# A change to a kernel

A Trainium2 kernel in raw Bass. Each change is traced through the code before it is run; then its result is given, and at the end why.

## The inputs

From the reference program:

~~~python
kernel_name = 'mk_metaformer_d1_conv_nchw128_r2_22f4ad'
~~~

The reference program's inputs, by name, type and shape:

~~~text
x: float32 [32, 64, 56, 56]
L0_conv_weight: float32 [64, 64, 3, 3]
L0_conv_gamma: float32 [64]
L0_conv_beta: float32 [64]
L0_conv_bn_mean: float32 [64]
L0_conv_bn_var: float32 [64]
L0_ffn_sigma: float32 [16]
L0_ffn_phi: float32 [2048, 16]
L0_ffn_M_u: float32 [4, 3, 64, 64]
L0_ffn_M_phi_plus: float32 [4, 16, 64, 64]
L0_ffn_M_phi_minus: float32 [4, 16, 64, 64]
L0_ffn_log_weights: float32 [4]
L0_ffn_gumbel: float32 [4]
~~~

## The kernel

This version passes the check below. Parts that the changes do not touch are left out, as marked.

~~~python
from contextlib import ExitStack
import numpy as np
import concourse.bass as bass
from concourse import mybir
F32 = mybir.dt.float32
BF16 = mybir.dt.bfloat16
F16 = mybir.dt.float16
I32 = mybir.dt.int32
ALU = mybir.AluOpType
ACT = mybir.ActivationFunctionType
AX = mybir.AxisListType.X
NIMG, CH, HGT, WID = 32, 64, 56, 56
TOK = HGT * WID
NBR = 4
# ... lines 15 to 17 left out
NA = 32
NB = TOK // NA
NSLOT = 64
NALPHA = 32
NROW = 2 * NSLOT
NUNIT = NSLOT // 2
NF = 2 * NALPHA
# ... lines 25 to 33 stand in the diff
ACH = 4
NTOK = NA // ACH
HALF = NTOK // 2
# ... lines 37 to 39 left out
ROWS_A = (NBR - 1) * NK
ROWS_B = NK
M_COLS = CH * CH
M_PIECES = ((0, 0, ROWS_A, 0), (1, 0, ROWS_B, ROWS_A), (1, KI, ROWS_B, ROWS_A))
# ... lines 44 to 51 left out
def constants():
# ... lines 53 to 62 left out
    fwd = np.zeros((NUNIT, 2, 2, NA, 2, 2, NALPHA))
    inv = np.zeros((NUNIT, 2, 2, 2, NALPHA, NA))
    for s in range(NSLOT):
# ... lines 66 to 83 left out
            g[1, 0, 0] = (-1.0) ** a[:, 0] / NFFT
        x = np.array([[re_re, re_im], [im_re, im_im]])
# ... lines 86 to 95 stand in the diff
    mask_col = mask.reshape(NB, NMASK * NBR)
# ... lines 97 to 107 stand in the diff
    return {k: np.ascontiguousarray(v, dtype=np.float32) for k, v in out.items()}
def rsqrt_guess(nc, link, y, v, t):
    link(nc.vector.tensor_scalar(t.bitcast(I32), v.bitcast(I32), 1, None, ALU.logical_shift_right))
    link(nc.vector.tensor_scalar(y.bitcast(I32), t.bitcast(I32), -1.0, float(RSQRT_MAGIC), ALU.mult, ALU.add))
# ... lines 112 to 115 left out
    for _ in range(NEWTON):
# ... lines 117 to 120 left out
    for _ in range(NEWTON):
# ... lines 122 to 127 left out
def two_by_two(eng, count, body, last_apart=0):
    body(0, 0, 1)
    body(1, 1, 1)
    with eng.Fori(1, (count - last_apart) // 2) as h:
        body(2 * h, 0, h + 1)
        body(2 * h + 1, 1, h + 1)
    for n in range(count - last_apart, count):
        body(n, n % 2, n // 2 + 1)
def known(n, *values):
    return isinstance(n, int) and n in values
def after_wait(eng, sem):
    eng.sem_inc(sem, 1)
def is_first(n):
    return known(n, 0)
def prepare(nc, d, keep):
    with ExitStack() as own:
        def sb(name, shape, dt=F32):
            return own.enter_context(nc.sbuf_tensor(name, shape, dt))
        def sem(name):
            return own.enter_context(nc.semaphore(name))
# ... lines 148 to 150 left out
        mix = sb("mix", [128, 64])
# ... lines 152 to 156 left out
        mask_rs = sb("mask_rs", [128, NMASK, NB])
        sgn_a = sb("sgn_a", [KI, NA])
# ... lines 159 to 166 stand in the diff
        loaded = {n: sem("loaded_" + n) for n in ("conv", "bn", "mix", "mask", "step1", "phi", "const", "sel")}
        zeroed, signed, turned = sem("zeroed"), sem("signed"), sem("turned")
        pow_done, exp_in, exp_done = sem("pow_done"), sem("exp_in"), sem("exp_done")
        step, filt_ready, filt_dft, filt_saved, filt_stored = (
            sem(n) for n in ("prep_step", "filt_ready", "filt_dft", "filt_saved", "filt_stored"))
        block = own.enter_context(nc.Block())
        @block.sync
        def _(sp):
            sp.dma_start(sig[:, 0, :], d["sigma"].partition_broadcast(KI)).then_inc(loaded["phi"], 16)
            sp.dma_start(phi[:], d["phi"].rearrange("(b a) k -> b a k", a=NA)).then_inc(loaded["phi"], 16)
            sp.dma_start(sgn_a[:], d["c_sign_a"]).then_inc(loaded["phi"], 16)
            sp.dma_start(s1[:], d["c_step1"]).then_inc(loaded["step1"], 16)
            for h in range(2):
                half = slice(CH * h, CH * h + CH)
                sp.dma_start(w_raw[half, :], d["weight"].rearrange("o i h w -> o (i h w)")).then_inc(loaded["conv"], 16)
                for n, name in enumerate(("gamma", "beta", "bn_mean", "bn_var")):
                    sp.dma_start(bn[half, n:n + 1], d[name].rearrange("(o a) -> o a", a=1)).then_inc(loaded["bn"], 16)
            sp.dma_start(keep["ident"][:], d["c_ident"]).then_inc(loaded["const"], 16)
# ... lines 185 to 190 stand in the diff
            for t, at, rows, of in M_PIECES:
                sp.dma_start(select[t][at:at + rows, :], d["c_select"][of:of + rows, :]).then_inc(loaded["sel"], 16)
                sp.dma_start(branch[t][at:at + rows, :], d["c_branch"][of:of + rows, :]).then_inc(loaded["sel"], 16)
            x_pairs = d["x"].rearrange("(q i) c h w -> q (i c) (h w)", i=2)
# ... lines 195 to 201 stand in the diff
                    if i < NBR - 1:
                        sp.dma_start(keep["m_raw"][0][rows, :], m).then_inc(keep["m_loaded"], 16)
# ... lines 204 to 207 left out
            sp.wait_ge(filt_stored, 16)
        @block.gpsimd
        def _(pool):
# ... lines 211 to 217 left out
        def _(act):
            act.wait_ge(loaded["conv"], 32)
            act.wait_ge(step, 1)
            for h in range(2):
                half = slice(CH * h, CH * h + CH)
# ... lines 223 to 227 left out
        def _(pe):
# ... lines 229 to 235 left out
            for t in range(9):
                mm = nc.tensor.transpose(p_w[:, t // 4, 128 * (t % 4):128 * (t % 4) + 128], w_diag[:, t, :],
# ... lines 238 to 240 left out
        def _(dve):
            n = [0]
            def link(ins):
                n[0] += 1
                ins.then_inc(step, 1)
                dve.wait_ge(step, n[0])
# ... lines 247 to 259 left out
            dve.wait_ge(loaded["conv"], 32)
# ... lines 261 to 265 left out
                                                ALU.mult, ALU.mult))
            link(nc.vector.tensor_tensor(bn[:, 10:11], bn[:, 2:3], bn[:, 9:10], ALU.mult))
# ... lines 268 to 275 stand in the diff
            dve.wait_ge(loaded["mix"], 32)
            link(nc.vector.tensor_tensor(mix[:, 8:12], mix[:, 0:4], mix[:, 4:8], ALU.add))
            link(nc.vector.tensor_reduce(mix[:, 16:17], mix[:, 8:12], AX, ALU.max))
            nc.vector.tensor_scalar(mix[:, 12:16], mix[:, 8:12], mix[:, 16:17], None, ALU.subtract).then_inc(exp_in, 1)
# ... lines 280 to 296 left out
            for i in range(NBR):
# ... lines 298 to 301 left out
                else:
                    link(nc.vector.scalar_tensor_tensor(mask_cs[:], mc, hard[0:NB, i:i + 1], mask_cs[:],
                                                        ALU.mult, ALU.add))
                    link(nc.vector.scalar_tensor_tensor(mask_rs[:], mask_row[:, :, i, :], hard[:, i:i + 1], mask_rs[:],
                                                        ALU.mult, ALU.add))
# ... lines 307 to 313 stand in the diff
                link(nc.vector.tensor_reduce(w_row, branch[t][p, :], AX, ALU.add))
                link(nc.vector.tensor_scalar(keep["select"][t][p, :], select[t][p, :], w_row, None, ALU.mult))
def norm_and_convolve(nc, d, keep):
    with ExitStack() as own:
        def sb(name, shape, dt=F32):
            return own.enter_context(nc.sbuf_tensor(name, shape, dt))
        def sem(name):
            return own.enter_context(nc.semaphore(name))
# ... lines 322 to 334 left out
        p_conv = own.enter_context(nc.psum_tensor("p_conv", [128, 2, 512], F32))
        p_xt = own.enter_context(nc.psum_tensor("p_xt", [128, 2, 512], F32))
        p_rt = own.enter_context(nc.psum_tensor("p_rt", [128, 2, 512], F32))
# ... lines 338 to 346 left out
        sp_turn = sem("sp_turn")
# ... lines 348 to 350 left out
        def _(sp):
            def load(q, slot):
                sp.dma_start(x_in[slot][:], x_pairs[q]).then_inc(x_loaded[slot], 16)
# ... lines 354 to 358 left out
            def body(q, slot, use):
# ... lines 360 to 376 left out
        def _(pe):
# ... lines 378 to 396 left out
            def turn(q, c):
# ... lines 398 to 401 left out
                for j in range(ACH):
                    a = ACH * c + j
                    mm = nc.tensor.transpose(p_rt[0:NB, c % 2, 128 * j:128 * j + 128], conv_y[:, a:TOK:NA],
                                             keep["ident"][:])
                mm.then_inc(rt_ready, 1)
            def body(q, slot, use):
# ... lines 408 to 411 left out
                for c in range(NTOK):
# ... lines 413 to 415 left out
                    for j in range(ACH):
                        a = ACH * c + j
                        mm = nc.tensor.transpose(p_xt[0:NB, c % 2, 128 * j:128 * j + 128], x_cen[:, a:TOK:NA],
# ... lines 419 to 422 left out
                for c in range(NCONV):
# ... lines 424 to 426 left out
                    for t in range(9):
                        rows = slice(CROWS * c + t // 3, CROWS * c + t // 3 + CROWS)
# ... lines 429 to 499 left out
        def _(pool):
# ... lines 501 to 503 left out
                def link(ins):
                    n[0] += 1
                    ins.then_inc(rstd2_step, 1)
                    pool.wait_ge(rstd2_step, REFINE_STEPS * q + n[0])
# ... lines 508 to 514 left out
            def body(q, slot, use):
# ... lines 516 to 540 left out
        def _(dve):
# ... lines 542 to 544 left out
                def link(ins):
                    n[0] += 1
                    ins.then_inc(guess2_step, 1)
                    dve.wait_ge(guess2_step, 4 * q + n[0])
# ... lines 549 to 559 left out
            def body(q, slot, use):
                first = is_first(q)
                n = [0]
                def link(ins):
                    n[0] += 1
                    ins.then_inc(step, 1)
                    dve.wait_ge(step, STEPS * q + n[0])
# ... lines 567 to 608 left out
                nc.vector.tensor_reduce(peak, keep["m_raw"][t][p, :], AX, ALU.max,
                                        apply_absolute_value=True).then_inc(row_peak_done, 1)
# ... lines 611 to 616 left out
            def link(ins):
                n[0] += 1
                ins.then_inc(rstd2_step, 1)
                dve.wait_ge(rstd2_step, REFINE_STEPS * q + n[0])
            rsqrt_newton(nc, link, st2[:, 3, :], st2[:, 2, :], st2[:, 4, :], st2[:, 5, :])
            dve.wait_ge(u_centered_late, NPAIR)
            for c in range(4):
# ... lines 624 to 651 stand in the diff
    assert NCH % RING == 0 and NCH % 2 == 0
    pos = {(s, k): p for s, k, p in chunks}
    with ExitStack() as own:
        def sb(name, shape, dt=F32):
            return own.enter_context(nc.sbuf_tensor(name, shape, dt))
        def sem(name):
# ... lines 658 to 757 stand in the diff
                eng.wait_ge(saved[at % 2], chunks_until(w, at, at % 2))
                return
            before = [(w, at) for w in range(u + 1) for stage, _, at in chunks
                      if chunk_is_there(stage, w) and at % RING == p % RING and (w < u or at < p)]
            if before:
                w, at = before[-1]
                eng.wait_ge(saved[at % 2], chunks_until(w, at, at % 2))
        def all_saved(eng, u, p):
            for e in range(2):
# ... lines 767 to 928 stand in the diff
            link(nc.vector.tensor_scalar(sc[:, 2:4].bitcast(I32), sc[:, 0:2].bitcast(I32), EXPONENT, None,
# ... lines 930 to 950 stand in the diff
            return own.enter_context(nc.sbuf_tensor(name, shape, dt))
        def sem(name):
            return own.enter_context(nc.semaphore(name))
# ... lines 954 to 957 left out
        p_turn = own.enter_context(nc.psum_tensor("p_turn", [128, 4, 512], F32))
# ... lines 959 to 962 left out
        sp_turn, pool_turn = sem("sp_turn"), sem("pool_turn")
        w_pairs = d["w"].rearrange("q r a n -> q r (a n)")
        out_pairs = d["out"].rearrange("(q i) c h w -> q (i c) (h w)", i=2)
        BANKS, LAG = 4, 2
# ... lines 967 to 973 left out
        def _(sp):
# ... lines 975 to 978 left out
            def body(q, slot, use):
# ... lines 980 to 1001 left out
        def _(pool):
            def body(q, slot, use):
                pool.wait_ge(out_saved, NTOK * q + NTOK)
                after_wait(pool, pool_turn)
                nc.gpsimd.dma_start(out_pairs[q], out_sb[slot][:].rearrange("p b a -> p (b a)")
                                    ).then_inc(out_stored[slot], 16)
# ... lines 1008 to 1011 left out
        def _(pe):
# ... lines 1013 to 1017 left out
                nc.tensor.matmul(p_out[0:NB, c % BANKS, :], keep["last"][:, ACH * c // MASKG, :],
                                 w_in[slot][:, 512 * c:512 * c + 512], start=True, stop=True).then_inc(out_ready, 1)
            def turn(q, slot, c):
# ... lines 1021 to 1024 left out
                for j in range(ACH):
                    a = ACH * c + j
                    mm = nc.tensor.transpose(p_turn[:, c % BANKS, NB * j:NB * j + NB], total[:, 128 * a:128 * a + 128],
                                             keep["ident"][0:NB, 0:NB])
                mm.then_inc(turned, 1)
            def body(q, slot, use):
                for c in range(NTOK):
                    last_step(q, slot, use, c)
                    if c >= LAG:
                        turn(q, slot, c - LAG)
                    elif not is_first(q):
                        turn(q - 1, 1 - slot, NTOK + c - LAG)
# ... lines 1037 to 1046 left out
        def _(dve):
            def body(q, slot, use):
                if known(q, *PREFETCHED):
                    dve.wait_ge(keep["x1_early_loaded"], 16 * len(PREFETCHED))
                else:
                    dve.wait_ge(x1_loaded[slot], 16 * (use - 1))
                total = x1_of(q, slot)
                for c in range(NTOK):
                    dve.wait_ge(out_ready, NTOK * q + c + 1)
                    v = total[:, 512 * c:512 * c + 512]
                    nc.vector.tensor_tensor(v, p_out[0:NB, c % BANKS, :], v, ALU.add).then_inc(summed, 1)
            two_by_two(dve, NPAIR, body, last_apart=2)
        @block.scalar
        def _(act):
            def body(q, slot, use):
                if not known(q, 0, 1):
                    act.wait_ge(out_stored[slot], 16 * (use - 1))
                for c in range(NTOK):
                    act.wait_ge(turned, NTOK * q + c + 1)
                    nc.scalar.activation(out_sb[slot][:, :, ACH * c:ACH * c + ACH],
                                         p_turn[:, c % BANKS, 0:ACH * NB].rearrange("p (a b) -> p b a", b=NB),
                                         ACT.Copy).then_inc(out_saved, 1)
            two_by_two(act, NPAIR, body)
# ... lines 1070 to 1075 stand in the diff
            return ctx.enter_context(nc.sbuf_tensor(name, shape, dt))
        keep = {
            "ident": sb("ident", [128, 128]),
            "center": sb("center", [128, 128]),
            "bn": sb("bn_scale_bias", [128, 2]),
            "conv_w": sb("conv_w", [128, 9, 128], BF16),
# ... lines 1082 to 1088 stand in the diff
            "m_loaded": ctx.enter_context(nc.semaphore("m_loaded")),
            "z_sb": sb("z_sb", [NROW, NTOK, TW]),
# ... lines 1091 to 1093 left out
        with ExitStack() as early:
            keep["x_in"] = [early.enter_context(nc.sbuf_tensor(f"x_in{i}", [128, TOK], F32)) for i in range(2)]
            keep["x_loaded"] = [early.enter_context(nc.semaphore(f"x_loaded{i}")) for i in range(2)]
            keep["pad"] = early.enter_context(nc.sbuf_tensor("signs_padded", [128, HGT + 2, WID + 2], BF16))
# ... lines 1098 to 1122 left out
~~~

## The check

Each version is built for the chip and then run in the instruction-level simulator with its race detector on. The run must end, and the outputs must be finite and agree with the reference within bounds. A version can fail by a data race, a semaphore race, a deadlock, NaN or inf, wrong values, a read of memory that it has not written, or a refusal by the build. The simulator fills memory that was never written with NaN and refuses most reads of bytes that still belong to an earlier tile.

## Change 1, to the kernel above

~~~diff
--- before.py
+++ after.py
@@ -25,9 +25,10 @@
 NK = 2 * KF + KU
 KI = 64
 KROWS = KI + NK
+KS = 3 * NK
 NPAIR = NIMG // 2
 PREFETCHED = (0, 1, NPAIR - 2, NPAIR - 1)
-ZCOLS = NIMG * CH + NK
+ZCOLS = NIMG * CH + KS
 CROWS = 8
 NCONV = HGT // CROWS
 CW = CROWS * WID
@@ -86,10 +87,8 @@
         fwd[u, sl, :, :, :, sl] = x.transpose(0, 2, 1, 3)
         inv[u, sl] = g
     fwd = fwd.reshape(NUNIT, 128, 128)
-    ib = np.zeros((NUNIT, 2, 2, NALPHA, 2, 2, 2, NA))
-    for h in range(2):
-        ib[:, h, :, :, :, h] = inv.transpose(0, 2, 4, 1, 3, 5)
-    inv = ib.reshape(NUNIT, 128, 2 * 128)
+    inv = np.broadcast_to(inv.transpose(0, 1, 4, 2, 3, 5)[:, None], (NUNIT, 2, 2, NALPHA, 2, 2, NA))
+    inv = inv.reshape(NUNIT, 128, 2 * 2 * NA)
     center = np.kron(np.eye(2), np.eye(CH) - 1.0 / CH)
     t = (np.arange(NMASK) * MASKG)[None, :] + NA * b[:, None]
     mask = np.stack([t < (TOK >> i) for i in range(NBR)], -1)
@@ -97,11 +96,12 @@
     mask_row = np.broadcast_to(mask.transpose(1, 2, 0).reshape(1, -1), (128, NMASK * NBR * NB))
     sign_a = np.broadcast_to((-1.0) ** np.arange(NA), (KI, NA))
     eye = np.tile(np.eye(NK), (NBR, 1))
-    select = np.zeros((NBR * NK, KROWS))
-    select[:, 0:NK], select[:, KI:KROWS] = eye, -eye
+    select = np.tile(eye, (1, 3))
+    low = np.zeros((KS, 2))
+    low[NK:2 * NK, 0], low[2 * NK:3 * NK, 1] = 1.0, 1.0
     branch = np.repeat(np.eye(NBR), NK, 0)
     out = {
-        "c_select": select, "c_branch": branch,
+        "c_select": select, "c_low": low, "c_branch": branch,
         "c_step1": s1, "c_step_last": s2, "c_fwd": fwd, "c_inv": inv, "c_center": center,
         "c_ident": np.eye(128), "c_mask_col": mask_col, "c_mask_row": mask_row, "c_sign_a": sign_a,
     }
@@ -159,8 +159,8 @@
         phi = sb("phi", [KI, NA, KF])
         sig = sb("sig", [KI, 3, KF])
         filt = sb("filt", [KI, NA, NK])
-        filt_z = sb("filt_z", [NROW, NA, NK])
-        select = [sb("select_a", [ROWS_A, KROWS]), sb("select_b", [KROWS, KROWS])]
+        filt_z = sb("filt_z", [NROW, NA, 3, NK])
+        select = [sb("select_a", [ROWS_A, KS]), sb("select_b", [KROWS, KS])]
         branch = [sb("branch_a", [ROWS_A, NBR]), sb("branch_b", [KROWS, NBR])]
         p_w = own.enter_context(nc.psum_tensor("p_w", [128, 4, 512], F32))
         p_f = own.enter_context(nc.psum_tensor("p_f", [128, 4, 512], F32))
@@ -185,6 +185,7 @@
             sp.dma_start(keep["center"][:], d["c_center"]).then_inc(loaded["const"], 16)
             sp.dma_start(mix[:, 0:4], d["log_weights"].partition_broadcast(128)).then_inc(loaded["mix"], 16)
             sp.dma_start(mix[:, 4:8], d["gumbel"].partition_broadcast(128)).then_inc(loaded["mix"], 16)
+            sp.dma_start(keep["low"][:], d["c_low"]).then_inc(loaded["sel"], 16)
             sp.dma_start(s2[:], d["c_step_last"]).then_inc(loaded["mask"], 16)
             sp.dma_start(mask_col[:], d["c_mask_col"]).then_inc(loaded["mask"], 16)
             sp.dma_start(mask_row[:].rearrange("p g i b -> p (g i b)"), d["c_mask_row"]).then_inc(loaded["mask"], 16)
@@ -195,7 +196,7 @@
             for q in range(2):
                 sp.dma_start(keep["x_in"][q][:], x_pairs[q]).then_inc(keep["x_loaded"][q], 16)
             sp.wait_ge(filt_saved, 4)
-            sp.dma_start(d["z"][:, :, NIMG * CH:ZCOLS], filt_z[:]).then_inc(filt_stored, 16)
+            sp.dma_start(d["z"][:, :, NIMG * CH:ZCOLS], filt_z[:].rearrange("p a n k -> p a (n k)")).then_inc(filt_stored, 16)
             for row, n, src in ((0, KF, d["M_plus"]), (KF, KF, d["M_minus"]), (2 * KF, KU, d["M_u"])):
                 for i in range(NBR):
                     rows, m = slice(i * NK + row, i * NK + row + n), src[i].rearrange("k d e -> k (d e)")
@@ -268,8 +269,9 @@
             link(nc.vector.tensor_tensor(keep["bn"][:, 1:2], bn[:, 1:2], bn[:, 10:11], ALU.subtract))
             for c in range(4):
                 dve.wait_ge(filt_dft, c + 1)
-                nc.vector.tensor_copy(filt_z[:, 8 * c:8 * c + 8, :].rearrange("p a k -> p (a k)"),
-                                      p_f[:, c, 0:8 * NK]).then_inc(filt_saved, 1)
+                nc.vector.tensor_copy(filt_z[:, 8 * c:8 * c + 8, :, :],
+                                      p_f[:, c, 0:8 * NK].rearrange("p (a k) -> p a k", k=NK).unsqueeze(2)
+                                      .to_broadcast([NROW, 8, 3, NK])).then_inc(filt_saved, 1)
             dve.wait_ge(turned, 1)
             link(nc.vector.tensor_copy(keep["conv_w"][:].rearrange("p t o -> p (t o)"),
                                        p_w[:, 0:3, :].rearrange("p a b -> p (a b)")[:, 0:9 * 128]))
@@ -307,7 +309,7 @@
             for g in range(NMASK):
                 link(nc.vector.tensor_scalar(keep["step1"][:, g, :], s1[:], mask_cs[:, g:g + 1], None, ALU.mult))
                 link(nc.vector.tensor_tensor(keep["last"][:, g, :], s2[:], mask_rs[:, g, :], ALU.mult))
-            dve.wait_ge(loaded["sel"], 16 * 2 * len(M_PIECES))
+            dve.wait_ge(loaded["sel"], 16 * 2 * len(M_PIECES) + 16)
             for t, at, rows, _ in M_PIECES:
                 p, w_row = slice(at, at + rows), keep["w_row"][at:at + rows, t:t + 1]
                 link(nc.vector.tensor_tensor(branch[t][p, :], branch[t][p, :], weight[p, :], ALU.mult))
@@ -624,28 +626,31 @@
                 v = u_t[q % 2][:, 2 * c:2 * c + 2, :].rearrange("p c (g n) -> p (c g) n", n=CH)
                 r = st2[:, 3, 16 * c:16 * c + 16].unsqueeze(2).to_broadcast([NB, 16, CH])
                 nc.vector.tensor_tensor(v, v, r, ALU.mult).then_inc(u_done, 1)
-PLAN = [("x", 4), ("t1", 4), ("h", 2), ("t2", 2), ("h", 2), ("t2", 2), ("h", 2), ("inv", 2), ("h", 2), ("inv", 2),
-        ("mix", 4)]
-TAIL = ("t1", "t2", "inv")
+PLAN = [("x", 4), ("h", 16), ("inv", 4), ("mix", 4)]
+LAG = 2
 RING = 7
 def unit_chunks():
-    seen, out = {}, []
+    out = []
     for stage, count in PLAN:
-        for _ in range(count):
-            k = seen.get(stage, 0)
-            seen[stage] = k + 1
+        for k in range(count):
             out.append((stage, k, len(out)))
     return out
 def chunk_is_there(stage, u):
-    return (u > 0) if stage in TAIL else (u < NUNIT)
+    return (u >= LAG) if stage == "inv" else (u < NUNIT)
 def chunks_until(u, p, engine=None):
     plan = unit_chunks()
     if isinstance(u, int):
         return sum(1 for w in range(u + 1) for stage, _, at in plan
                    if chunk_is_there(stage, w) and (w < u or at <= p) and engine in (None, at % 2))
     per_unit = sum(1 for _, _, at in plan if engine in (None, at % 2))
-    missing = sum(1 for stage, _, at in plan if stage in TAIL and engine in (None, at % 2))
+    missing = LAG * sum(1 for stage, _, at in plan if stage == "inv" and engine in (None, at % 2))
     return per_unit * u - missing + sum(1 for _, _, at in plan if at <= p and engine in (None, at % 2))
+def units(eng, body):
+    for u in range(4):
+        body(u, u % 2, u // 2 + 1)
+    with eng.Fori(2, NUNIT // 2) as h:
+        body(2 * h, 0, h + 1)
+        body(2 * h + 1, 1, h + 1)
 def mix_frequencies(nc, d, keep):
     chunks = unit_chunks()
     NCH = len(chunks)
@@ -658,100 +663,91 @@
             return own.enter_context(nc.semaphore(name))
         z_in = [sb(f"z_in{i}", [128, ZCOLS]) for i in range(2)]
         fwd = [sb(f"fwd{i}", [128, 128]) for i in range(2)]
-        inv = [sb(f"inv{i}", [128, 2, 128]) for i in range(2)]
+        inv = [sb(f"inv{i}", [128, 2, 2 * NA]) for i in range(2)]
         xf = sb("xf", [128, NF, NIMG])
         hf = sb("hf", [128, NF, 2, CH])
-        y1 = sb("y1", [128, 8, 2, 2, CH])
-        y2 = sb("y2", [128, 16, 2, 2, NALPHA])
-        yt = sb("yt", [128, 16, 2, CH])
-        wf = sb("wf", [128, 2, 16, CH])
-        v_mov = [sb(f"v_mov{i}", [KROWS, NF], F16) for i in range(2)]
-        m_sta = [sb(f"m_sta{i}", [KROWS, CH, 128], F16) for i in range(2)]
-        sc = sb("sc", [128, 12])
+        y1 = [sb(f"y1_{i}", [128, 16, 128]) for i in range(2)]
+        yt = [sb(f"yt{i}", [128, 2, 8, 2, CH]) for i in range(2)]
+        wf = [sb(f"wf{i}", [128, 2, 2, 8, CH]) for i in range(2)]
+        v_sum = sb("v_sum", [KS, 2, NF], F16)
+        v_high = sb("v_high", [KS, 2, NF], F16)
+        v_turned = sb("v_turned", [KS, 2, NF], F16)
+        m_high = sb("m_high", [KS, CH * CH // 512, CH, 512 // CH], F16)
+        m_sta = sb("m_sta", [KS, CH, CH], F16)
+        sc = sb("sc", [128, 16])
         ring = own.enter_context(nc.psum_tensor("ring", [128, RING, 512], F32))
         p_v = own.enter_context(nc.psum_tensor("p_v", [128, 512], F32))
         z_loaded = [sem(f"z_loaded{i}") for i in range(2)]
-        inv_loaded = [sem(f"inv_loaded{i}") for i in range(2)]
-        chunk_ready, v_ready, v_saved, w_stored, w_free = (
-            sem(n) for n in ("chunk_ready", "v_ready", "v_saved", "w_stored", "w_free"))
-        sp_turn, pool_turn = sem("sp_turn"), sem("pool_turn")
-        m_ready, m_high_zeroed, m_low_zeroed, v_high, scaled, scale_step, reals_done = (
-            sem(n) for n in ("m_ready", "m_high_zeroed", "m_low_zeroed", "v_high", "scaled", "scale_step", "reals_done"))
-        m_saved = [sem("m_high_saved"), sem("m_low_saved")]
+        yt_loaded = [sem(f"yt_loaded{i}") for i in range(2)]
+        w_stored = [sem(f"w_stored{i}") for i in range(2)]
+        chunk_ready, v_ready, v_rounded, v_saved, reals_fixed, y_stored = (
+            sem(n) for n in ("chunk_ready", "v_ready", "v_rounded", "v_saved", "reals_fixed", "y_stored"))
+        sp_turn, pool_turn, pe_turn = (sem(n) for n in ("sp_turn", "pool_turn", "pe_turn"))
+        m_ready, m_rounded, m_saved, scaled, scale_step = (
+            sem(n) for n in ("m_ready", "m_rounded", "m_saved", "scaled", "scale_step"))
         M_CHUNKS = CH * CH // 512
         DCH = 512 // CH
+        V_PARTS = 3
         saved = [sem("saved_by_act"), sem("saved_by_dve")]
+        M_SCALE, V_SCALE, UNSCALE, M_LOW, V_LOW, V_MINUS = 8, 9, 10, 12, 13, 14
         z_units = d["z"].rearrange("(u r) a c -> u (r a) c", r=4)
-        w_units = d["w"].rearrange("(h q) (u s r) a n -> u h s (r a) q n", s=2, r=2, h=2)
+        w_units = d["w"].rearrange("(c q) (u s r) a n -> u c s (r a) q n", s=2, r=2, c=2)
+        y_in = d["y"].rearrange("t s p n -> t p s n")
+        y_out = d["y"].rearrange("t s (j c h i) n -> t h (s j) c (i n)", j=4, c=2, h=2)
         block = own.enter_context(nc.Block())
-        def out_of(stage, k, u_prev):
-            def view(bank):
-                if stage == "mix":
-                    return (y1[:, 4 * (k % 2):4 * (k % 2) + 4, :, k // 2, :],
-                            bank.rearrange("p (a r e) -> p a r e", r=2, e=CH))
-                if stage == "t1":
-                    r, part = divmod(k, 2)
-                    return (y2[:, :, :, r, 16 * part:16 * part + 16],
-                            bank.rearrange("p (f h m) -> p m h f", h=2, m=16))
-                if stage == "t2":
-                    return yt[:, 4 * k:4 * k + 4, :, :].rearrange("p m s e -> p (m s e)"), bank
-                g, s = divmod(k, 2)
-                return wf[:, s, 8 * g:8 * g + 8, :].rearrange("p m e -> p (m e)"), bank
-            return view
         @block.sync
         def _(sp):
-            def load(u, slot):
+            def load_z(u, slot):
                 sp.dma_start(z_in[slot][:], z_units[u]).then_inc(z_loaded[slot], 16)
                 sp.dma_start(fwd[slot][:], d["c_fwd"][u]).then_inc(z_loaded[slot], 16)
-            def load_inv(u, slot):
-                sp.dma_start(inv[slot][:].rearrange("p n f -> p (n f)"), d["c_inv"][u]).then_inc(inv_loaded[slot], 16)
             def body(u, slot, use):
-                if not known(u, NUNIT - 1):
-                    if not is_first(u):
-                        sp.wait_ge(chunk_ready, chunks_until(u - 1, pos["mix", 3]))
-                        after_wait(sp, sp_turn)
-                    load(u + 1, 1 - slot)
-                    if not is_first(u):
-                        sp.wait_ge(chunk_ready, chunks_until(u, pos["inv", 3]))
-                        after_wait(sp, sp_turn)
-                    load_inv(u + 1, 1 - slot)
+                if not known(u, NUNIT - 2, NUNIT - 1):
+                    sp.wait_ge(chunk_ready, chunks_until(u, pos["x", 3]))
+                    after_wait(sp, sp_turn)
+                    load_z(u + 2, slot)
+                for e in range(2):
+                    sp.wait_ge(saved[e], chunks_until(u, pos["mix", 3], e))
+                after_wait(sp, sp_turn)
+                sp.dma_start(y_in[slot], y1[slot][:]).then_inc(y_stored, 16)
+                sp.wait_ge(y_stored, 16 * u + 16)
+                after_wait(sp, sp_turn)
+                for h in range(2):
+                    sp.dma_start(yt[slot][64 * h:64 * h + 64].rearrange("p c i r e -> p c (i r e)"), y_out[slot, h]
+                                 ).then_inc(yt_loaded[slot], 16)
+                sp.dma_start(inv[slot][:].rearrange("p r n -> p (r n)"), d["c_inv"][u]).then_inc(yt_loaded[slot], 16)
             def load_x1(n):
                 q, tile = PREFETCHED[n], keep["x1_early"][n]
                 sp.dma_start(tile[0:NB].rearrange(keep["x1_shapes"][n]), d["x1"][q]).then_inc(keep["x1_early_loaded"], 16)
-            load_inv(0, 0)
             sp.wait_ge(keep["z_stored"], 16 * NPAIR + 16)
-            load(0, 0)
-            body(0, 0, 1)
-            body(1, 1, 1)
-            for e in range(2):
-                sp.wait_ge(m_saved[e], 2 * M_CHUNKS)
+            load_z(0, 0)
+            load_z(1, 1)
+            sp.wait_ge(m_saved, M_CHUNKS)
+            for u in range(4):
+                body(u, u % 2, u // 2 + 1)
             for n in range(len(PREFETCHED)):
                 load_x1(n)
-            with sp.Fori(1, NUNIT // 2 - 1) as h:
+            with sp.Fori(2, NUNIT // 2 - 1) as h:
                 body(2 * h, 0, h + 1)
                 body(2 * h + 1, 1, h + 1)
             for u in (NUNIT - 2, NUNIT - 1):
                 body(u, u % 2, u // 2 + 1)
         @block.gpsimd
         def _(pool):
-            def store(u):
+            def store(v, slot):
                 for e in range(2):
-                    pool.wait_ge(saved[e], chunks_until(u + 1, pos["inv", 3], e))
+                    pool.wait_ge(saved[e], chunks_until(v + LAG, pos["inv", 3], e))
                 after_wait(pool, pool_turn)
-                for h in range(2):
+                for c in range(2):
                     for s in range(2):
-                        nc.gpsimd.dma_start(w_units[u, h, s], wf[64 * h:64 * h + 64, s].rearrange(
-                            "p (q i) e -> p q (i e)", i=2)).then_inc(w_stored, 16)
-                pool.wait_ge(w_stored, 64 * (u + 1))
-                pool.sem_inc(w_free, 1)
-            pool.sem_inc(w_free, 1)
-            nc.gpsimd.memset(m_sta[1][:].rearrange("k e n -> k (e n)").bitcast(F32), 0.0).then_inc(m_low_zeroed, 1)
-            for part in v_mov:
-                nc.gpsimd.memset(part[:].bitcast(F32), 0.0).then_inc(m_low_zeroed, 1)
-            store(0)
-            with pool.Fori(1, NUNIT - 1) as u:
-                store(u)
-            store(NUNIT - 1)
+                        nc.gpsimd.dma_start(w_units[v, c, s], wf[slot][64 * c:64 * c + 64, s].rearrange(
+                            "p h (q i) e -> p (h q) (i e)", i=2)).then_inc(w_stored[slot], 16)
+            for v in range(2):
+                store(v, v)
+            with pool.Fori(1, NUNIT // 2) as h:
+                store(2 * h, 0)
+                store(2 * h + 1, 1)
+            for t in range(2):
+                pool.wait_ge(w_stored[t], 64 * (NUNIT // 2))
         def bank_free(eng, u, p):
             if not isinstance(u, int):
                 w, at = (u, p - RING) if p >= RING else (u - 1, p - RING + NCH)
@@ -767,162 +763,158 @@
                 eng.wait_ge(saved[e], chunks_until(u, p, e))
         @block.tensor
         def _(pe):
-            def unit(u, slot, use, head, tail):
+            def filters(u, slot, use):
+                pe.wait_ge(z_loaded[slot], 32 * use)
+                if not is_first(u):
+                    pe.wait_ge(v_saved, V_PARTS * u)
+                nc.tensor.matmul(p_v[0:KS, 0:2 * NF], z_in[slot][:, NIMG * CH:ZCOLS], fwd[slot][:],
+                                 start=True, stop=True).then_inc(v_ready, 1)
+            def x_chunk(u, slot, k, bank):
+                for j in range(4):
+                    at = CH * (8 * k + 2 * j)
+                    mm = nc.tensor.matmul(bank[:, 128 * j:128 * j + 128], z_in[slot][:, at:at + 2 * CH], fwd[slot][:],
+                                          start=True, stop=True)
+                return mm
+            def h_chunk(u, k, bank):
+                if k == 0:
+                    pe.wait_ge(v_saved, V_PARTS * u + V_PARTS)
+                    if is_first(u):
+                        pe.wait_ge(reals_fixed, 3)
+                for i in range(4):
+                    for half, v in enumerate((v_sum, v_turned)):
+                        mm = nc.tensor.matmul(bank[CH * half:CH * half + CH, 128 * i:128 * i + 128], m_sta[:, 4 * k + i, :],
+                                              v[:].rearrange("k r f -> k (r f)"), start=True, stop=True,
+                                              tile_position=(0, CH * half))
+                return mm
+            def mix_chunk(u, k, bank):
+                if k == 0:
+                    all_saved(pe, u, pos["h", 15])
+                for i in range(4):
+                    for j in range(4):
+                        f = 16 * k + 4 * i + j
+                        mm = nc.tensor.matmul(bank[32 * j:32 * j + 32, 128 * i:128 * i + 128], xf[:, f, :],
+                                              hf[:, f, :, :].rearrange("p r e -> p (r e)"),
+                                              start=True, stop=True, tile_position=(0, 32 * j))
+                return mm
+            def inverse(u, slot, use):
+                pe.wait_ge(yt_loaded[slot], 48 * (use - 1))
+                for k in range(4):
+                    bank_free(pe, u, pos["inv", k])
+                after_wait(pe, pe_turn)
+                for r in range(2):
+                    for k in range(4):
+                        h, s = divmod(k, 2)
+                        rows = slice(32 * k, 32 * k + 32)
+                        bank = ring[:, pos["inv", k] % RING, :]
+                        for c in range(2):
+                            mm = nc.tensor.matmul(bank[64 * c:64 * c + 64, :], inv[slot][rows, r, :],
+                                                  yt[slot][rows, c, :, r, :], start=(r == 0), stop=(r == 1),
+                                                  tile_position=(32 * k, 64 * c))
+                        if r == 1:
+                            mm.then_inc(chunk_ready, 1)
+            def body(u, slot, use):
+                head, tail = not (isinstance(u, int) and u >= NUNIT), not known(u, 0, 1)
                 if head:
-                    pe.wait_ge(z_loaded[slot], 32 * use)
-                    if not is_first(u):
-                        pe.wait_ge(v_saved, 2 * u)
-                    lhs = z_in[slot][:, NIMG * CH:ZCOLS]
-                    nc.tensor.matmul(p_v[0:NK, 0:NF], lhs, fwd[slot][:, 0:NF], start=True, stop=True)
-                    nc.tensor.matmul(p_v[KI:KROWS, 0:NF], lhs, fwd[slot][:, NF:2 * NF], start=True,
-                                     stop=True).then_inc(v_ready, 1)
+                    filters(u, slot, use)
                 for stage, k, p in chunks:
-                    if not (tail if stage in TAIL else head):
+                    if stage == "inv":
+                        if tail and k == 0:
+                            inverse(u, slot, use)
+                        continue
+                    if not head:
                         continue
                     bank_free(pe, u, p)
                     bank = ring[:, p % RING, :]
                     if stage == "x":
-                        for j in range(4):
-                            at = CH * (8 * k + 2 * j)
-                            mm = nc.tensor.matmul(bank[:, 128 * j:128 * j + 128], z_in[slot][:, at:at + 2 * CH],
-                                                  fwd[slot][:], start=True, stop=True)
+                        mm = x_chunk(u, slot, k, bank)
                     elif stage == "h":
-                        if k == 0:
-                            pe.wait_ge(v_saved, 2 * u + 2)
-                        for i in range(8):
-                            for n, (m, v) in enumerate(((0, 0), (0, 1), (1, 0))):
-                                mm = nc.tensor.matmul(bank[:, NF * i:NF * i + NF], m_sta[m][:, 8 * k + i, :],
-                                                      v_mov[v][:], start=(n == 0), stop=(n == 2))
-                    elif stage == "mix":
-                        if k == 0:
-                            all_saved(pe, u, pos["h", 7])
-                            if is_first(u):
-                                pe.wait_ge(reals_done, 3)
-                        for i in range(4):
-                            for j in range(4):
-                                f = 16 * k + 4 * i + j
-                                mm = nc.tensor.matmul(bank[32 * j:32 * j + 32, 128 * i:128 * i + 128], xf[:, f, :],
-                                                      hf[:, f, :, :].rearrange("p r e -> p (r e)"),
-                                                      start=True, stop=True, tile_position=(0, 32 * j))
-                    elif stage == "t1":
-                        if k == 0:
-                            all_saved(pe, u - 1, pos["mix", 3])
-                        r, part = divmod(k, 2)
-                        for i in range(4):
-                            mm = nc.tensor.transpose(bank[:, 128 * i:128 * i + 128],
-                                                     y1[:, 4 * part + i, r, :, :].rearrange("p s e -> p (s e)"),
-                                                     keep["ident"][:])
-                    elif stage == "t2":
-                        if k == 0:
-                            all_saved(pe, u, pos["t1", 3])
-                        for i in range(4):
-                            mm = nc.tensor.transpose(bank[:, 128 * i:128 * i + 128],
-                                                     y2[:, 4 * k + i, :, :, :].rearrange("p h r f -> p (h r f)"),
-                                                     keep["ident"][:])
+                        mm = h_chunk(u, k, bank)
                     else:
-                        g, s = divmod(k, 2)
-                        if s == 0:
-                            all_saved(pe, u, pos["t2", 2 * g + 1])
-                        if k == 0:
-                            pe.wait_ge(inv_loaded[1 - slot], 16 * (use if slot else use - 1))
-                        mm = nc.tensor.matmul(bank, inv[1 - slot][:, s, :], yt[:, 8 * g:8 * g + 8, s, :],
-                                              start=True, stop=True)
+                        mm = mix_chunk(u, k, bank)
                     mm.then_inc(chunk_ready, 1)
-            def body(u, slot, use):
-                unit(u, slot, use, True, not is_first(u))
             for c in range(M_CHUNKS):
                 if c >= RING:
-                    for e in range(2):
-                        pe.wait_ge(m_saved[e], 2 * (c - RING + 1))
+                    pe.wait_ge(m_saved, c - RING + 1)
                 half, at = divmod(512 * c, M_COLS // 2)
                 last = slice(KI * half, KI * half + ROWS_B)
-                nc.tensor.matmul(ring[0:KROWS, c % RING, :], keep["select"][0][:],
+                nc.tensor.matmul(ring[0:KS, c % RING, :], keep["select"][0][:],
                                  keep["m_raw"][0][:, 512 * c:512 * c + 512], start=True, stop=False)
-                mm = nc.tensor.matmul(ring[0:KROWS, c % RING, :], keep["select"][1][last, :],
-                                      keep["m_raw"][1][last, at:at + 512], start=False, stop=True)
-                mm.then_inc(m_ready, 1)
-            for e in range(2):
-                pe.wait_ge(m_saved[e], 2 * M_CHUNKS)
-            two_by_two(pe, NUNIT, body)
-            unit(NUNIT, 0, NUNIT // 2 + 1, False, True)
-        def m_part(n, copy_of, c):
-            at = KI * copy_of
-            return (m_sta[n][at:at + NK, :, CH * copy_of + DCH * c:CH * copy_of + DCH * c + DCH]
-                    .rearrange("k e d -> k d e"),
-                    ring[at:at + NK, c % RING, :].rearrange("k (d e) -> k d e", e=CH))
+                nc.tensor.matmul(ring[0:KS, c % RING, :], keep["select"][1][last, :],
+                                 keep["m_raw"][1][last, at:at + 512], start=False, stop=True).then_inc(m_ready, 1)
+            pe.wait_ge(m_saved, M_CHUNKS)
+            units(pe, body)
+            body(NUNIT, 0, NUNIT // 2 + 1)
+            body(NUNIT + 1, 1, NUNIT // 2 + 1)
+        def m_bank(c):
+            return ring[0:KS, c % RING, :].rearrange("k (d e) -> k e d", e=CH)
         def saver(eng, which, copy):
             mine = [(stage, k) for stage, k, p in chunks if p % 2 == which]
             first_inv = min(k for stage, k in mine if stage == "inv")
-            last_h = max(k for stage, k in mine if stage == "h")
-            def unit(u, head, tail):
-                if head and which:
-                    eng.wait_ge(v_ready, u + 1)
-                    for at in (0, KI):
-                        nc.vector.tensor_scalar(v_mov[0][at:at + NK, :], p_v[at:at + NK, 0:NF],
-                                                sc[at:at + NK, V_SCALE:V_SCALE + 1], None, ALU.mult).then_inc(v_high, 1)
-                    eng.wait_ge(v_high, 2 * u + 2)
-                    for at in (0, KI):
-                        nc.vector.scalar_tensor_tensor(v_mov[1][at:at + NK, :], p_v[at:at + NK, 0:NF],
-                                                       sc[at:at + NK, V_SCALE:V_SCALE + 1], v_mov[0][at:at + NK, :],
-                                                       ALU.mult, ALU.subtract).then_inc(v_saved, 1)
+            first_mix = min(k for stage, k in mine if stage == "mix")
+            def unit(u, slot, use):
+                head, tail = not (isinstance(u, int) and u >= NUNIT), not known(u, 0, 1)
                 for stage, k, p in chunks:
-                    if p % 2 != which or not (tail if stage in TAIL else head):
+                    if p % 2 != which or not (tail if stage == "inv" else head):
                         continue
                     eng.wait_ge(chunk_ready, chunks_until(u, p))
                     bank = ring[:, p % RING, :]
-                    if (stage, k) == ("inv", first_inv):
-                        eng.wait_ge(w_free, u)
                     if stage == "x":
                         src = bank.rearrange("p (j r f) -> p r f j", r=2, f=NF)
                         for i, r in ((0, 0), (0, 1), (1, 0), (1, 1)):
                             ins = copy(xf[CH * r:CH * r + CH, :, 8 * k + i:8 * k + 8:2], src[CH * i:CH * i + CH, r])
-                        ins.then_inc(saved[which], 1)
                     elif stage == "h":
-                        src = bank.rearrange("p (e f) -> p f e", f=NF)
-                        e8 = slice(8 * k, 8 * k + 8)
-                        copy(hf[:, :, 0, e8], src)
-                        copy(hf[0:CH, :, 1, e8], src[CH:2 * CH], -1.0)
-                        copy(hf[CH:2 * CH, :, 1, e8], src[0:CH]).then_inc(saved[which], 1)
+                        ins = copy(hf[:, :, :, 4 * k:4 * k + 4], bank.rearrange("p (e r f) -> p f r e", r=2, f=NF))
+                    elif stage == "mix":
+                        if k == first_mix and not known(u, 0, 1):
+                            eng.wait_ge(y_stored, 16 * u - 16)
+                        ins = copy(y1[slot][:, 4 * k:4 * k + 4, :].rearrange("p s n -> p (s n)"), bank)
                     else:
-                        dst, src = out_of(stage, k, u)(bank)
-                        copy(dst, src).then_inc(saved[which], 1)
-                    if is_first(u) and which and (stage, k) == ("h", last_h):
-                        for e in range(2):
-                            eng.wait_ge(saved[e], chunks_until(u, pos["h", 7], e))
-                        nc.vector.tensor_scalar(hf[CH:2 * CH, 0, 1, :], hf[CH:2 * CH, 0, 0, :], -1.0, None,
-                                                ALU.mult).then_inc(reals_done, 1)
-                        nc.vector.memset(hf[0:CH, 0, 1, :], 0.0).then_inc(reals_done, 1)
-                        eng.wait_ge(reals_done, 1)
-                        nc.vector.memset(hf[CH:2 * CH, 0, 0, :], 0.0).then_inc(reals_done, 1)
+                        h, s = divmod(k, 2)
+                        if k == first_inv and not known(u, 2, 3):
+                            eng.wait_ge(w_stored[slot], 64 * (use - 2))
+                        ins = copy(wf[slot][:, s, h, :, :].rearrange("p i e -> p (i e)"), bank)
+                    ins.then_inc(saved[which], 1)
             return unit
-        M_SCALE, V_SCALE, UNSCALE = 8, 9, 10
         @block.scalar
         def _(act):
-            def copy(dst, src, scale=1.0):
-                return nc.scalar.activation(dst, src, ACT.Copy, scale=scale)
-            act.wait_ge(m_high_zeroed, 1)
+            def copy(dst, src):
+                return nc.scalar.activation(dst, src, ACT.Copy)
             act.wait_ge(scaled, 1)
             for c in range(M_CHUNKS):
                 act.wait_ge(m_ready, c + 1)
-                for copy_of in range(2):
-                    dst, src = m_part(0, copy_of, c)
-                    nc.scalar.activation(dst, src, ACT.Copy, scale=sc[KI * copy_of:KI * copy_of + NK, M_SCALE:M_SCALE + 1]
-                                         ).then_inc(m_saved[0], 1)
+                nc.scalar.activation(m_high[:, c, :, :], m_bank(c), ACT.Copy, scale=sc[0:KS, M_LOW:M_LOW + 1]
+                                     ).then_inc(m_rounded, 1)
             unit = saver(act, 0, copy)
-            two_by_two(act, NUNIT, lambda u, slot, use: unit(u, True, not is_first(u)))
-            unit(NUNIT, False, True)
+            units(act, unit)
+            unit(NUNIT, 0, NUNIT // 2 + 1)
+            unit(NUNIT + 1, 1, NUNIT // 2 + 1)
         @block.vector
         def _(dve):
-            def copy(dst, src, scale=None):
-                if scale is None:
-                    return nc.vector.tensor_copy(dst, src)
-                return nc.vector.tensor_scalar(dst, src, scale, None, ALU.mult)
+            def copy(dst, src):
+                return nc.vector.tensor_copy(dst, src)
             n = [0]
             def link(ins):
                 n[0] += 1
                 ins.then_inc(scale_step, 1)
                 dve.wait_ge(scale_step, n[0])
-            nc.vector.memset(m_sta[0][:].rearrange("k e n -> k (e n)").bitcast(F32), 0.0).then_inc(m_high_zeroed, 1)
+            def split_filters(u):
+                dve.wait_ge(v_ready, u + 1)
+                both = p_v[0:KS, 0:2 * NF].rearrange("k (r f) -> k r f", r=2)
+                nc.vector.tensor_scalar(v_high[:], both, sc[0:KS, V_LOW:V_LOW + 1], None, ALU.mult).then_inc(v_rounded, 1)
+                dve.wait_ge(v_rounded, u + 1)
+                scale, minus = sc[0:KS, V_SCALE:V_SCALE + 1], sc[0:KS, V_MINUS:V_MINUS + 1]
+                nc.vector.scalar_tensor_tensor(v_sum[:], both, scale, v_high[:], ALU.mult, ALU.subtract
+                                               ).then_inc(v_saved, 1)
+                nc.vector.scalar_tensor_tensor(v_turned[:, 0, :], both[:, 1, :], minus, v_high[:, 1, :],
+                                               ALU.mult, ALU.add).then_inc(v_saved, 1)
+                nc.vector.scalar_tensor_tensor(v_turned[:, 1, :], both[:, 0, :], scale, v_high[:, 0, :],
+                                               ALU.mult, ALU.subtract).then_inc(v_saved, 1)
+                if is_first(u):
+                    dve.wait_ge(v_saved, V_PARTS)
+                    nc.vector.tensor_copy(v_turned[:, 1, 0:1], v_sum[:, 1, 0:1]).then_inc(reals_fixed, 1)
+                    dve.wait_ge(reals_fixed, 1)
+                    nc.vector.memset(v_sum[:, 1, 0:1], 0.0).then_inc(reals_fixed, 1)
+                    nc.vector.memset(v_turned[:, 0, 0:1], 0.0).then_inc(reals_fixed, 1)
             link(nc.vector.tensor_tensor(sc[:, 0:1], keep["peak"][:, 0:1], keep["peak"][:, 1:2], ALU.max))
             link(nc.vector.tensor_scalar(sc[:, 1:2], keep["peak"][:, 2:3], float(PHI_LEN), 1.0, ALU.mult, ALU.max))
             link(nc.vector.tensor_scalar(sc[:, 0:1], sc[:, 0:1], 2.0 * NBR, 1e-30, ALU.mult, ALU.max))
@@ -930,21 +922,28 @@
                                          ALU.bitwise_and))
             link(nc.vector.tensor_scalar(sc[:, 8:10].bitcast(I32), sc[:, 2:4].bitcast(I32), -1.0,
                                          float((2 * 127 + HALF_TOP) << 23), ALU.mult, ALU.add))
+            link(nc.vector.tensor_tensor(sc[0:KS, M_LOW:M_LOW + 1], sc[0:KS, M_SCALE:M_SCALE + 1], keep["low"][:, 1:2],
+                                         ALU.mult))
+            link(nc.vector.tensor_tensor(sc[0:KS, V_LOW:V_LOW + 1], sc[0:KS, V_SCALE:V_SCALE + 1], keep["low"][:, 0:1],
+                                         ALU.mult))
+            link(nc.vector.tensor_scalar(sc[:, V_MINUS:V_MINUS + 1], sc[:, V_SCALE:V_SCALE + 1], -1.0, None, ALU.mult))
             nc.vector.memset(sc[:, 11:12], 0.0).then_inc(scaled, 1)
             link(nc.vector.scalar_tensor_tensor(sc[:, 10:11], sc[:, 2:3], 2.0 ** (-2 * HALF_TOP), sc[:, 3:4],
                                                 ALU.mult, ALU.mult))
             link(nc.vector.tensor_scalar(keep["last"][:], keep["last"][:], sc[:, UNSCALE:UNSCALE + 1], None, ALU.mult))
-            dve.wait_ge(m_low_zeroed, 3)
             for c in range(M_CHUNKS):
-                dve.wait_ge(m_saved[0], 2 * c + 2)
-                for copy_of in range(2):
-                    dst, src = m_part(1, copy_of, c)
-                    nc.vector.scalar_tensor_tensor(dst, src, sc[KI * copy_of:KI * copy_of + NK, M_SCALE:M_SCALE + 1],
-                                                   m_part(0, copy_of, c)[0], ALU.mult, ALU.subtract
-                                                   ).then_inc(m_saved[1], 1)
+                dve.wait_ge(m_rounded, c + 1)
+                nc.vector.scalar_tensor_tensor(m_sta[:, :, DCH * c:DCH * c + DCH], m_bank(c),
+                                               sc[0:KS, M_SCALE:M_SCALE + 1], m_high[:, c, :, :],
+                                               ALU.mult, ALU.subtract).then_inc(m_saved, 1)
             unit = saver(dve, 1, copy)
-            two_by_two(dve, NUNIT, lambda u, slot, use: unit(u, True, not is_first(u)))
-            unit(NUNIT, False, True)
+            def body(u, slot, use):
+                if not (isinstance(u, int) and u >= NUNIT):
+                    split_filters(u)
+                unit(u, slot, use)
+            units(dve, body)
+            body(NUNIT, 0, NUNIT // 2 + 1)
+            body(NUNIT + 1, 1, NUNIT // 2 + 1)
 def finish(nc, d, keep):
     with ExitStack() as own:
         def sb(name, shape, dt=F32):
@@ -1070,6 +1069,7 @@
 def build(nc, d):
     d["z"] = nc.dram_tensor("z_scratch", [NROW, NA, ZCOLS], F32).ap()
     d["w"] = nc.dram_tensor("w_scratch", [NPAIR, NROW, NA, 128], F32).ap()
+    d["y"] = nc.dram_tensor("y_scratch", [2, 16, 128, 128], F32).ap()
     d["x1"] = nc.dram_tensor("x1_scratch", [NPAIR, NB, NA * 128], F32).ap()
     with ExitStack() as ctx:
         def sb(name, shape, dt=F32):
@@ -1082,7 +1082,8 @@
             "step1": sb("step1_masked", [NB, NMASK, NROW]),
             "last": sb("last_masked", [NROW, NMASK, NB]),
             "m_raw": [sb("m_raw_a", [ROWS_A, M_COLS]), sb("m_raw_b", [KROWS, M_COLS // 2])],
-            "select": [sb("select_weighted_a", [ROWS_A, KROWS]), sb("select_weighted_b", [KROWS, KROWS])],
+            "select": [sb("select_weighted_a", [ROWS_A, KS]), sb("select_weighted_b", [KROWS, KS])],
+            "low": sb("low_rows", [KS, 2]),
             "w_row": sb("w_row", [ROWS_A, 2]),
             "peaks": sb("peaks", [128, 3]),
             "peak": sb("peak", [128, 3]),
~~~

### Trace

1. Hunks in order.
- Constants: `KS = 3 * NK` is added and `ZCOLS` becomes 2048 + KS.
- `c_inv` gets rows (h, slot, alpha) and columns (r, component, a), 128 x 128 per unit. `c_select` becomes three copies of `eye`, and `c_low` is new.
- `prepare`: `filt_z` is tripled, `select` has KS columns, `keep["low"]` is loaded on `loaded["sel"]`, and the copy from `p_f` is broadcast.
- `PLAN` becomes x 4, h 16, inv 4, mix 4. `LAG = 2`; `chunk_is_there`, `chunks_until` and `units` change.
- `mix_frequencies`: buffers `y1`, `yt`, `wf`, `v_sum`, `v_high`, `v_turned`, `m_high`, `m_sta`; new semaphores; a DRAM trip through `d["y"]`; all five queues are rewritten.
- `build`: `y_scratch`, `low_rows` and wider weighted select tiles.

2. Does `loaded["sel"]` count match? There are three pieces with two loads each, plus `low`: 7 x 16 = 112. The wait is `16 * 2 * len(M_PIECES) + 16` = 112. `keep["low"]` is read later on the same queue that waited. Closed.

3. Is the three-part product right? `low` marks rows NK..2NK in column 0 and 2NK..3NK in column 1. `v_high` is zero except in block 1, so `v_sum` holds (high, low, high). `m_high` is nonzero only in block 2, so `m_sta` holds (high, high, low). The contraction is hh + lh + hl, the old three matmuls. `v_turned` holds (-im, re), which gives partitions 64..127 of `hf` as before. For f = 0 the copy puts im into `v_turned[:, 1, 0:1]`, and both memsets give zeros. They follow `wait_ge(v_saved, V_PARTS)` and `wait_ge(reals_fixed, 1)`, and PE waits for 3. Values agree.

4. Can `split_filters(u+1)` overwrite `v_sum` while h chunks of u read it? It waits `v_ready` u+2, incremented by `filters(u+1)`, which PE issues after the h chunks of u. The Trainium skill's TensorE page states that matmuls start and complete in program order. `p_v` is protected by `wait_ge(v_saved, V_PARTS * u)`. Closed.

5. M preparation: 8 chunks over 7 banks. Chunk 7 waits `m_saved` 1, set by DVE after it waited for ACT's `m_rounded` on bank 0. `m_high[:, c, :, :]` and `m_bank(c)` are both [KS, 64, 8]. The reads of `sc` at `M_LOW` follow `scaled`, whose memset comes after the links. Closed.

6. Layout of the DRAM trip. Mix puts f = 16k + 4i + j at partition 32j + image and index s = 4k + i. In `y_out` the stride of s (16384) is four times that of j (4096), so `(s j)` merges to f. The image is 16c + 8h + i. `yt` then has partition 64h + f, matching the rows (h, slot, alpha) of `inv`. Store: pair 8c + 4h + q, which is `(c q)` in `w_units`. Shapes agree: [64, 2, 1024] for the load and [64, 8, 128] for the store. Closed.

7. Inverse on PE. Positions 20..23 use banks 6, 0, 1, 2. Each k has its own row tile 32k and its own bank; c selects partitions 0..63 or 64..127, different quadrants. `start=(r == 0)` therefore clears only its own pair, and different row tiles do not share a bank, which the PSUM page warns against. Closed on the order of writes.

8. Reuse of `y1`, `yt` and `y`. The mix saver of u waits `y_stored` 16u - 16, meaning stores 0..u-2. SP waits each store before the next, so no later increment can fill that count. Loads of `yt[slot]` for u follow the saved mix of u, hence the inverse of u - 2 on PE, which waited `48 * (use - 1)`. The same chain orders the overwrite of `y_in[slot]` after the earlier reads. For u = 4, use = 3: 96, two rounds of three DMAs. Closed.

9. `z_in`: `load_z(u + 2, slot)` waits for x 3 of u; filters and x are the only readers of `z_in` and `fwd`. SP covers u = 0..3, h = 2..14 gives 4..29, then 30 and 31. Loads stop at unit 31. Closed.

10. `wf`: at u = 4 the inv saver waits `64 * (use - 2)` = 64 on slot 0, which is store 0. Four DMAs give 64. Store v = 0 waits for unit 2, so no cycle here.

11. Do Pool's waits reach values that the savers produce? `store(v, slot)` waits `saved[e]` for `chunks_until(v + LAG, pos["inv", 3], e)`. For v = 0 and 1 the argument is an int and the exact sum is used. In `pool.Fori(1, NUNIT // 2)`, h runs 1..15 (the end is exclusive, as `units` follows the same bound with `body(NUNIT, ...)`). So v runs 2..31 as a loop value, and `v + LAG` takes the formula `per_unit * u - missing + sum(...)`.
Per engine: per_unit = 14; missing = 2 x 2 = 4; positions up to 23 of one parity number 12.
First trip, v = 2, u = 4: 56 - 4 + 12 = 64. Actual: units 0, 1 give 12 each, 2, 3 give 14 each, making 52, plus 12 in unit 4. It matches.
Middle, v = 14, u = 16: 224 - 4 + 12 = 232. Actual: 24 + 14 x 14 + 12 = 232. It matches.
Last trip, h = 15, v = 30, u = 32: 448 - 4 + 12 = 456.

12. Is 456 ever reached? Units 32 and 33 have only inv chunks: `chunk_is_there` gives x, h and mix only for `u < NUNIT`, and the savers' `head` is false there. Per engine the total is 24 + 30 x 14 + 2 + 2 = 448. The exact value for unit 32 would be 446. The formula counts ten x and h chunks per engine in unit 32 that no engine runs. So Pool waits for 456 while `saved[e]` stops at 448. For v = 31 the formula asks 470. The removed version ran `pool.Fori(1, NUNIT - 1)` and then `store(NUNIT - 1)` with an int, which kept the tail unit out of the formula; that peel is gone.

13. Does another loop have the same fault? PE, ACT and DVE pass ints for `NUNIT` and `NUNIT + 1`. SP's loop asks only for existing units, at most 29. Only Pool is affected.

14. Does anything stop earlier? The `wf` saver in unit 33 waits `w_stored[1]` 64 x 15, from store 29, whose wait is for unit 31 and is valid. So other engines finish, and only Pool stays at store 30. Space in `mix_frequencies`: with NK left out, its own tiles change by roughly a hundred bytes plus z columns, since `m_sta` shrinks by as much as the second `y1`, `yt`, `wf` and `m_high` add, together with the removed `y2`. `filt_z` grows in `prepare`, whose total cannot be formed, as lines are left out.

15. Weighing: data flow, slots and banks close. The wait in Pool's last loop trip asks for 456 where 448 is the final count, on every schedule. The forecast is a hang near the end of `mix_frequencies`. The residual risk is a space refusal by the build, which would come first but nothing printed shows it.

Verdict before the run: it deadlocks (chance of passing: 3 in 100).

### Result

The version deadlocked.

~~~text
DeadlockException: Deadlock detected!
simulate(): machine quiescent with 5 timeline(s) still parked — deadlock:
  The program has branches, so an instruction said to be still to come may never run.
  Core 0: PL is stuck at I-3714 (EventSemaphore, just before kernel.py:742): saved_by_act (Sem172) is 448 and must be >= 456. Everything found on this core that adds to it has run; ACT I-5743 (Activation, kernel.py:881) is the last in program order.
  Core 0: DVE is stuck at I-6127 (EventSemaphore, just before kernel.py:1056): barrier_Pool_Activation_PE_DVE_SP_release (Sem97) is 0 and must be >= 1. PL I-6132 (EventSemaphore, just before kernel.py:1005) would add 4, but comes 25 instructions after I-3714, where PL is stuck; 1 more instruction would add to it.
  Core 0: ACT is stuck at I-6123 (EventSemaphore, just before kernel.py:1065): barrier_Pool_Activation_PE_DVE_SP_release (Sem97) is 0 and must be >= 1. PL I-6132 (EventSemaphore, just before kernel.py:1005) would add 4, but comes 25 instructions after I-3714, where PL is stuck; 1 more instruction would add to it.
  Core 0: SP is stuck at I-6129 (EventSemaphore, just before kernel.py:975): barrier_Pool_Activation_PE_DVE_SP_release (Sem97) is 0 and must be >= 1. PL I-6132 (EventSemaphore, just before kernel.py:1005) would add 4, but comes 25 instructions after I-3714, where PL is stuck; 1 more instruction would add to it.
  ... the rest is left out
~~~

## Trying a fix

Steps 11 and 12 found this fault: PL stands at `saved_by_act` 448 against 456, the wait of `store(2 * h, 0)` in the last trip of `pool.Fori(1, NUNIT // 2)`. The repair must pass the last two stores as ints, so that tail units are counted exactly.

~~~diff
--- before.py
+++ after.py
@@ -744,7 +744,9 @@
             for v in range(2):
                 store(v, v)
-            with pool.Fori(1, NUNIT // 2) as h:
+            with pool.Fori(1, NUNIT // 2 - 1) as h:
                 store(2 * h, 0)
                 store(2 * h + 1, 1)
+            for v in (NUNIT - 2, NUNIT - 1):
+                store(v, v % 2)
             for t in range(2):
                 pool.wait_ge(w_stored[t], 64 * (NUNIT // 2))
~~~

The loop now ends with store 29, whose wait is 442 for unit 31, an exact count. Stores 30 and 31 wait for 446 and 448 per engine, both reached. Each slot still gets sixteen stores, so the closing waits for 1024 hold. Space and the earlier units have already passed. The remaining risk is a value error, or a fault in `finish`, which the stopped run never reached. Chance of passing: 91 in 100.

The patched version passed the check.

The run confirms the cure: the check passes with the same waits for the same stores, only the last two counted exactly. The patch adds no order, and gives up nothing but a shorter loop with two stores written out. `finish`, which the stopped run had not completed, now passes too. The patched version was not run on a chip.

## Why change 1 failed

The rule that decides the case comes from the code: a wait for more increments than the program makes never passes. Before the change, the peeled `store(NUNIT - 1)` passed an int, so the tail unit took the exact sum and the loop's closed formula met only full units. The Trainium skill's page on debugging hangs lists unsatisfiable semaphore waits as a cause, so a chip would hang too (not run).

The trace in hindsight. The forecast was right, by the true cause: steps 11 and 12 found it.

Two side claims in step 14 are false. "other engines finish, and only Pool stays at store 30": they finish their saves, but the message reports five parked timelines, with DVE, ACT and SP waiting for Pool's release. "change by roughly a hundred bytes plus z columns": without the z columns, `inv` loses 1024 bytes, the v tiles gain 512 and `sc` gains 16, so the change is 496 bytes less.

The space doubt that rested on left-out lines is settled: the build accepted the kernel. The run of the patched version reported none of the other faults checked.

To carry over. When a pipelined stage lags and a loop computes its semaphore count by a closed formula, evaluate the formula at the loop's last trip. Units past the end that run only some stages need their exact count, for instance by peeling them out of the loop.
